# A change to a kernel

A Trainium2 kernel in raw Bass. Each change is traced through the code before it is run; then its result is given, and at the end why.

## The inputs

From the reference program:

~~~python
kernel_name = 'mk_conv_preact_d1_conv_nchw256_r2_aa4662'
_drawn_inputs = setup_inputs
def setup_inputs(seed: int=0):
    np.random.seed(seed)
    _w = jnp.asarray
    def _rec_inputs():
        import jax
        import jax.numpy as jnp
        _gk = jax.random.key(seed)
        x = -8.268e-05 + 0.9999 * jax.random.normal(jax.random.fold_in(_gk, 1), (32, 128, 56, 56), jnp.float32)
        return x
    x = _rec_inputs()
    def _L0_conv_setup():
        import jax, jax.numpy as jnp
        import numpy as np
        EPS = 0.0001
        def _zca_forward(x, weight, bias, groups=16):
            N, C, H, W = x.shape
            G = groups
            c = C // G
            M = N * H * W
            xf = jnp.transpose(x, (1, 0, 2, 3)).reshape(C, M)
            mu = jnp.mean(xf, axis=1, keepdims=True)
            xc = xf - mu
            xg = xc.reshape(G, c, M)
            cov = jnp.einsum('gim,gjm->gij', xg, xg) / M
            cov = cov + EPS * jnp.eye(c, dtype=x.dtype)
            e, v = jnp.linalg.eigh(cov)
            inv_sqrt = jax.lax.rsqrt(e)
            proj = jnp.einsum('gik,gk,gjk->gij', v, inv_sqrt, v)
            xw = jnp.einsum('gij,gjm->gim', proj, xg).reshape(C, M)
            out = xw * weight + bias
            return jnp.transpose(out.reshape(C, N, H, W), (1, 0, 2, 3))
        key = jax.random.key(seed)
        k1, k2 = jax.random.split(key)
        N, C, H, W = (32, 128, 56, 56)
        x = jax.random.normal(k1, (N, C, H, W), dtype=jnp.float32)
        weight = jax.random.uniform(k2, (C, 1), dtype=jnp.float32)
        bias = jnp.zeros((C, 1), dtype=jnp.float32)
        return {'x': x, 'weight': weight, 'bias': bias}
    _L0_conv_all = _L0_conv_setup()
    _L0_conv_in = {k: v for k, v in _L0_conv_all.items() if k in ('weight', 'bias')}
    del _L0_conv_all
    return {'x': x, 'L0_conv_weight': _L0_conv_in['weight'], 'L0_conv_bias': _L0_conv_in['bias']}
def setup_inputs(seed=0):
    import zlib
    import numpy as np
    out = dict(_drawn_inputs(seed))
    spreads = {'L0_conv_bias': (0.0, 0.1)}
    factors = {}
    for name, (base, spread) in spreads.items():
        noise = np.random.default_rng([zlib.crc32(name.encode()), seed]).standard_normal(out[name].shape)
        drawn = base * np.exp(spread * noise) if base else spread * noise
        out[name] = jnp.asarray(drawn.astype(out[name].dtype))
    for name, factor in factors.items():
        out[name] = (out[name] * factor).astype(out[name].dtype)
    return out
~~~

## The kernel

This version passes the check below.

~~~python
from contextlib import ExitStack
import numpy as np
import concourse.bass as bass
from concourse import mybir
ALU = mybir.AluOpType
ACT = mybir.ActivationFunctionType
AX = mybir.AxisListType
F32 = mybir.dt.float32
F16 = mybir.dt.float16
P = 128
N, C, HW = 32, 128, 56 * 56
CG = 8
GROUPS = C // CG
GN = 4
TILES = N * CG // P
SAMPLES = N // TILES
RING = 3
GN_EPS, ZCA_EPS = 1e-5, 1e-4
Y_SCALE = 256.0
TRACE = 8.002
BN = 448
BN_CHUNKS = HW // BN
SPLIT = 784
SPLITS = TILES * HW // SPLIT
LOW = 392
LOWS = TILES * HW // LOW
APPLY = 448
APPLY_CHUNKS = TILES * HW // APPLY
REST = HW % P
QUADS = TILES * (HW // (4 * P)) + 1
QT = HW // (4 * P)
HALF_SLOTS = 28
POLY = [(5.140391, -5.1224), (2.54983, -0.6431659), (2.47836, -0.6337678), (2.319821, -0.6127667),
        (2.036406, -0.5746435), (1.707804, -0.5293551), (1.528766, -0.5040983), (1.500535, -0.5000757)]
ITERS = len(POLY)
HOP_MU, HOP_COV = 0, 1
HOP_M = [None] + [2 * k + 1 for k in range(1, ITERS)]
HOP_YUZ = [2 * k + 2 for k in range(ITERS)]
HOP_T = 2 * ITERS + 1
HOP_V, HOP_ROOT, HOP_TURN = HOP_T + 1, HOP_T + 2, HOP_T + 3
HOPS = HOP_T + 4
READS = HOPS - 1
STAT_OPS = 12
MEAN_OPS = 3
POOL_OPS = 5
TAIL_OPS = 5
HOP_AT = [2] + [3 + k for k in range(1, HOP_TURN)] + [25]
GRAM_READ_AT = 5
STAT_MEAN_AT, STAT_VAR_AT = 13, 15
DVE_LAG = 4
BN_AT = [0, 1, 2, 3, 5, 6, 7, 8, 9, 10, 12, 13, 14, 15]
LOW_AT = [3 + (3 * p) // 2 for p in range(LOWS)]
QUAD_AT = [3 + 2 * q for q in range(QUADS)]
COLS = {}
_at = 0
for _name, _w in (("ident", P), ("avg", P), ("bmask", P), ("ones", P), ("gmask", 64), ("sel", CG),
                  ("e16", 2 * CG), ("expand", P), ("eps", CG), ("eye2", 2 * CG), ("eye15", CG),
                  ("ai", 2 * CG * ITERS)):
    COLS[_name] = (_at, _at + _w)
    _at += _w
CONST_COLS = _at
def constants():
    k = np.zeros((P, CONST_COLS), np.float32)
    p = np.arange(P)
    def put(name, a):
        lo, hi = COLS[name]
        k[:a.shape[0], lo:hi] = a
    put("ident", np.eye(P))
    put("avg", (p[:, None] // GN == p[None] // GN) / GN)
    put("bmask", p[:, None] // CG == p[None] // CG)
    put("ones", np.ones((P, P)))
    ch, part = p // 2, p % 2
    put("gmask", (ch[:, None] // CG == np.arange(64)[None] // CG) * np.where(part == 1, 1.0, 2.0)[:, None]
        / (N * HW * Y_SCALE ** 2))
    put("sel", ch[:, None] % CG == np.arange(CG)[None])
    e = (p[:, None] % CG == np.arange(CG)[None]) / (N * Y_SCALE)
    put("e16", np.concatenate([e, -2.0 * e], 1))
    put("expand", p[None] % CG == np.arange(CG)[:, None])
    eye = np.eye(CG)
    put("eps", eye * (ZCA_EPS / TRACE))
    put("eye2", np.concatenate([eye, eye], 1))
    put("eye15", 1.5 * eye)
    put("ai", np.concatenate([eye * a for a, b in POLY for _ in range(2)], 1))
    return k
def zca_residual(nc: bass.Bass, x: bass.AP, weight: bass.AP, bias: bass.AP, const: bass.AP, out: bass.AP):
    with ExitStack() as ctx:
        def sb(name, shape, dt=F32):
            return ctx.enter_context(nc.sbuf_tensor(name, shape, dt))
        def ps(name, shape, dt=F32):
            return ctx.enter_context(nc.psum_tensor(name, shape, dt))
        def sem(name):
            return ctx.enter_context(nc.semaphore(name))
        x_ring = sb("x_ring", [P, RING, TILES, HW])
        hl_ring = sb("hl_ring", [P, RING, TILES, HW, 2], F16)
        out_buf = sb("out_buf", [P, TILES, HW])
        hl_t = sb("hl_t", [P, 3, 4 * P, 2], F16)
        cst = sb("cst", [P, CONST_COLS])
        wb8 = sb("wb8", [CG, 2, GROUPS])
        wb = sb("wb", [P, GROUPS, 3])
        wb_g = sb("wb_g", [P, 3])
        bn = sb("bn", [P, TILES, BN_CHUNKS, 6])
        mv = sb("mv", [P, RING, TILES, 2])
        dev = sb("dev", [P, RING, TILES])
        var = sb("var", [P, TILES])
        vareps = sb("vareps", [P, TILES])
        root = sb("root", [P, TILES])
        rec = sb("rec", [P, TILES])
        scale = sb("scale", [P, RING, TILES])
        y_mul = sb("y_mul", [P, RING, TILES])
        neg_mean = sb("neg_mean", [P, RING, TILES])
        y_add = sb("y_add", [P, RING, TILES])
        dr = sb("dr", [P, TILES])
        drs = sb("drs", [P, 1])
        e_dr = sb("e_dr", [P, RING, 2 * CG])
        mu = sb("mu", [P, 2 * CG])
        g_masked = sb("g_masked", [P, 64])
        g_red = sb("g_red", [P, CG])
        cov = sb("cov", [CG, CG])
        pp = sb("pp", [CG, 2 * CG])
        yuz = sb("yuz", [CG, 3 * CG])
        tz = sb("tz", [CG, CG])
        res = sb("res", [CG, CG])
        zx = sb("zx", [CG, P])
        rmu = sb("rmu", [P, CG])
        pmu = sb("pmu", [P, 1])
        shift = sb("shift", [P, 1])
        pb = sb("pb", [P, P])
        rw = sb("rw", [P, TILES])
        a_mat = sb("a_mat", [P, TILES, P])
        a_hi = sb("a_hi", [P, RING, TILES, P], F16)
        a_lo = sb("a_lo", [P, RING, TILES, P], F16)
        fin_mul = sb("fin_mul", [P, RING, TILES])
        fin_add = sb("fin_add", [P, RING, TILES])
        ps_apply = ps("ps_apply", [P, 3, 512])
        ps_turn = ps("ps_turn", [P, 2, 512])
        ps_gram = ps("ps_gram", [P, 512])
        ps_small = ps("ps_small", [P, 512])
        ps_stat = ps("ps_stat", [P, 512])
        x_landed = [[sem(f"x_landed_{r}_{s}") for s in range(TILES)] for r in range(RING)]
        out_stored = [sem(f"out_stored_{s}") for s in range(TILES)]
        const_landed = sem("const_landed")
        wb_product = sem("wb_product")
        wb_ready = sem("wb_ready")
        bn_done = sem("bn_done")
        stat_step = sem("stat_step")
        stat_mm = sem("stat_mm")
        root_done = sem("root_done")
        y_ready = sem("y_ready")
        h_ready = sem("h_ready")
        l_ready = sem("l_ready")
        turned = sem("turned")
        turn_copied = sem("turn_copied")
        gram_done = sem("gram_done")
        gram_masked = sem("gram_masked")
        gram_reduced = sem("gram_reduced")
        solve_mm = sem("solve_mm")
        solve_read = sem("solve_read")
        cov_copied = sem("cov_copied")
        res_copied = sem("res_copied")
        tail_step = sem("tail_step")
        a_hi_ready = sem("a_hi_ready")
        a_lo_ready = sem("a_lo_ready")
        applied = sem("applied")
        out_ready = sem("out_ready")
        mean_step = sem("mean_step")
        pool_tail = sem("pool_tail")
        passed = sem("passed")
        x_dram = x.rearrange("(s n) (g c) h w -> g s n c (h w)", s=TILES, c=CG)
        out_dram = out.rearrange("(s n) (g c) h w -> g s n c (h w)", s=TILES, c=CG)
        def k_(name, rows=P):
            lo, hi = COLS[name]
            return cst[0:rows, lo:hi]
        ai = k_("ai", CG)
        s_mu = ps_small[:, 0:16]
        s_cov = ps_small[0:CG, 16:24]
        s_mm = ps_small[0:CG, 24:40]
        s_yuz = ps_small[0:CG, 56:80]
        s_t = ps_small[0:CG, 80:88]
        s_v = ps_small[0:CG, 88:96]
        s_zx = ps_small[0:CG, 96:224]
        s_root = ps_small[:, 224:232]
        s_mean = ps_stat[:, 0:2]
        s_var = ps_stat[:, 2:4]
        s_turn = ps_small[:, 256:512]
        s_wb = ps_small[:, 128:160]
        def wait_apart(eng, semaphore, value):
            eng.wait_ge(semaphore, value)
            eng.sem_inc(passed, 1)
        def ring_of(g, slot, c):
            return (APPLY_CHUNKS * slot + c) % 3
        def in_step(lo, i, hi=GROUPS):
            return not isinstance(i, int) or lo <= i < hi
        def pipeline(eng, step, first, loop_lo, loop_hi, last):
            for i in range(first, loop_lo):
                step(i, i % RING, (i + 1) // RING)
            with eng.Fori(0, (loop_hi - loop_lo) // RING) as trip:
                for u in range(RING):
                    step(trip * RING + (loop_lo + u), (loop_lo + u) % RING, trip + (loop_lo + u + 1) // RING)
            for i in range(loop_hi, last + 1):
                step(i, i % RING, (i + 1) // RING)
        FULL_LO, FULL_HI = 3, 3 + RING * 4
        LAST = GROUPS + 1
        assert FULL_HI + 1 <= GROUPS
        block = ctx.enter_context(nc.Block())
        @block.sync
        def _(sp):
            def load(g, slot, s):
                sp.dma_start(x_ring[:, slot, s, :], x_dram[g, s]).then_inc(x_landed[slot][s], 16)
            for s in range(TILES):
                load(0, 0, s)
            sp.dma_start(cst[:], const).then_inc(const_landed, 16)
            with nc.allow_non_contiguous_dma(reason="256 channel scalars, once"):
                sp.dma_start(wb8[:, 0, :], weight.rearrange("(g j) o -> j (g o)", j=CG)).then_inc(const_landed, 16)
                sp.dma_start(wb8[:, 1, :], bias.rearrange("(g j) o -> j (g o)", j=CG)).then_inc(const_landed, 16)
            for g in range(1, RING):
                for s in range(TILES):
                    load(g, g, s)
            def step(i, slot, visit):
                for s in range(TILES):
                    if in_step(0, i, GROUPS - RING):
                        sp.wait_ge(l_ready, LOWS * i + LOWS // TILES * (s + 1))
                        load(i + RING, slot, s)
                    if in_step(2, i, GROUPS + 2):
                        sp.wait_ge(out_ready, APPLY_CHUNKS * (i - 2) + APPLY_CHUNKS // TILES * (s + 1))
                        sp.dma_start(out_dram[i - 2, s], out_buf[:, s, :]).then_inc(out_stored[s], 16)
            pipeline(sp, step, 0, FULL_LO, FULL_LO + RING * 3, LAST)
            for s in range(TILES):
                sp.wait_ge(out_stored[s], 16 * GROUPS)
        @block.gpsimd
        def _(pool):
            def split(g, slot):
                wait_apart(pool, stat_step, STAT_OPS * (g + 1))
                for a in range(SPLITS + 1):
                    if a < SPLITS:
                        if a % (SPLITS // TILES) == 0 and (not isinstance(g, int) or g >= RING):
                            tiles = a // (SPLITS // TILES) + 1
                            wait_apart(pool, applied, APPLY_CHUNKS * (g - RING) + APPLY_CHUNKS // TILES * tiles)
                        y, h, by, plus = piece(slot, a)
                        nc.gpsimd.tensor_scalar(h, y, by, plus, ALU.mult, ALU.add).then_inc(h_ready, 1)
                    if a > 0:
                        y, h, by, plus = piece(slot, a - 1)
                        wait_apart(pool, h_ready, SPLITS * g + a)
                        nc.gpsimd.tensor_scalar(y, y, by, plus, ALU.mult, ALU.add).then_inc(y_ready, 1)
                    if a < MEAN_OPS:
                        mean_of_channels(g, slot, a)
                    if a == MEAN_OPS and in_step(0, g - 1):
                        tail_begin(g - 1, (slot - 1) % RING)
            def piece(slot, a):
                s, b = divmod(a, SPLITS // TILES)
                px = slice(b * SPLIT, (b + 1) * SPLIT)
                return (x_ring[:, slot, s, px], hl_ring[:, slot, s, px, 1],
                        y_mul[:, slot, s:s + 1], y_add[:, slot, s:s + 1])
            def mean_of_channels(g, slot, a):
                if a > 0:
                    wait_apart(pool, mean_step, MEAN_OPS * g + a)
                if a == 0:
                    ins = nc.gpsimd.tensor_tensor(dr[:], dev[:, slot], y_mul[:, slot], ALU.mult)
                if a == 1:
                    ins = nc.gpsimd.tensor_tensor(drs[:], dr[:, 0:1], dr[:, 1:2], ALU.add)
                if a == 2:
                    ins = nc.gpsimd.tensor_scalar(e_dr[:, slot], k_("e16"), drs[:, 0:1], None, ALU.mult)
                ins.then_inc(mean_step, 1)
            def tail_begin(g, slot):
                nc.gpsimd.tensor_copy(wb_g[:], wb[:, bass.ds(g, 1), :].rearrange("p a b -> p (a b)")).then_inc(pool_tail, 1)
                wait_apart(pool, pool_tail, POOL_OPS * g + 1)
                nc.gpsimd.tensor_scalar(rw[:], y_mul[:, slot], wb_g[:, 1:2], None, ALU.mult).then_inc(pool_tail, 1)
                nc.gpsimd.tensor_scalar(fin_mul[:, slot], scale[:, slot], 1.0, None, ALU.mult).then_inc(pool_tail, 1)
            def tail_end(g, slot):
                wait_apart(pool, tail_step, TAIL_OPS * (g + 1))
                nc.gpsimd.tensor_scalar(shift[:], pmu[:], wb_g[:, 0:1], wb_g[:, 2:3],
                                        ALU.mult, ALU.add).then_inc(pool_tail, 1)
                wait_apart(pool, pool_tail, POOL_OPS * g + 4)
                nc.gpsimd.tensor_scalar(fin_add[:, slot], neg_mean[:, slot], -1.0, shift[:, 0:1],
                                        ALU.mult, ALU.add).then_inc(pool_tail, 1)
            pool.wait_ge(wb_ready, 1)
            pool.wait_ge(const_landed, 48)
            def step(i, slot, visit):
                if in_step(0, i):
                    split(i, slot)
                elif in_step(0, i - 1):
                    tail_begin(i - 1, (slot - 1) % RING)
                if in_step(0, i - 1):
                    tail_end(i - 1, (slot - 1) % RING)
            pipeline(pool, step, -1, FULL_LO, FULL_HI, LAST)
        @block.vector
        def _(dve):
            def stats_rows(g, slot):
                wait_apart(dve, bn_done, TILES * BN_CHUNKS * (g + 1))
                for s in range(TILES):
                    nc.vector.bn_aggr(mv[:, slot, s, :], bn[:, s].rearrange("p b k -> p (b k)")).then_inc(stat_step, 1)
            def stats_mean(g, slot):
                dve.wait_ge(stat_mm, 2 * g + 1)
                nc.vector.tensor_tensor(dev[:, slot], mv[:, slot, :, 0], s_mean, ALU.subtract).then_inc(stat_step, 1)
                dve.wait_ge(stat_step, STAT_OPS * g + 3)
                for s in range(TILES):
                    d = dev[:, slot, s:s + 1]
                    nc.vector.scalar_tensor_tensor(out=var[:, s:s + 1], in0=d, scalar=d, in1=mv[:, slot, s, 1:2],
                                                   op0=ALU.mult, op1=ALU.add).then_inc(stat_step, 1)
                nc.vector.tensor_tensor(neg_mean[:, slot], dev[:, slot], mv[:, slot, :, 0],
                                        ALU.subtract).then_inc(stat_step, 1)
            def stats_var(g, slot):
                dve.wait_ge(stat_mm, 2 * g + 2)
                nc.vector.tensor_scalar(vareps[:], s_var, GN_EPS, 0.25 / Y_SCALE ** 2,
                                        ALU.add, ALU.mult).then_inc(stat_step, 1)
            def stats_end(g, slot, part):
                if part == 0:
                    dve.wait_ge(root_done, g + 1)
                    nc.vector.reciprocal(rec[:], root[:]).then_inc(stat_step, 1)
                if part == 1:
                    dve.wait_ge(stat_step, STAT_OPS * g + 8)
                    for s in range(TILES):
                        nc.vector.scalar_tensor_tensor(out=scale[:, slot, s:s + 1], in0=vareps[:, s:s + 1],
                                                       scalar=rec[:, s:s + 1], in1=root[:, s:s + 1],
                                                       op0=ALU.mult, op1=ALU.add).then_inc(stat_step, 1)
                if part == 2:
                    dve.wait_ge(stat_step, STAT_OPS * g + 10)
                    nc.vector.reciprocal(y_mul[:, slot], scale[:, slot]).then_inc(stat_step, 1)
                    dve.wait_ge(stat_step, STAT_OPS * g + 11)
                    nc.vector.tensor_tensor(y_add[:, slot], neg_mean[:, slot], y_mul[:, slot],
                                            ALU.mult).then_inc(stat_step, 1)
            def low_part(g, slot, p):
                if p % (LOWS // SPLITS) == 0:
                    dve.wait_ge(y_ready, SPLITS * g + p // (LOWS // SPLITS) + 1)
                s, b = divmod(p, LOWS // TILES)
                px = slice(b * LOW, (b + 1) * LOW)
                hl = hl_ring[:, slot, s, px]
                nc.vector.tensor_tensor(hl[:, :, 0], x_ring[:, slot, s, px], hl[:, :, 1],
                                        ALU.subtract).then_inc(l_ready, 1)
            def gram_masked_blocks(g):
                dve.wait_ge(gram_done, QUADS * (g + 1))
                nc.vector.tensor_tensor(g_masked[:], ps_gram[:, 0:64], k_("gmask"),
                                        ALU.mult).then_inc(gram_masked, 1)
            def gram_sum(g):
                dve.wait_ge(gram_masked, g + 1)
                nc.vector.tensor_reduce(g_red[:], g_masked[:].rearrange("p (n i) -> p i n", i=CG),
                                        AX.X, ALU.add).then_inc(gram_reduced, 1)
            def read_hop(g, slot, k):
                if k == HOP_COV:
                    dve.wait_ge(solve_mm, HOPS * g + k + 1)
                    nc.vector.scalar_tensor_tensor(out=cov[:], in0=s_cov, scalar=0.5 / TRACE, in1=k_("eps", CG),
                                                   op0=ALU.mult, op1=ALU.add).then_inc(cov_copied, 1)
                    dve.wait_ge(cov_copied, g + 1)
                    twice = cov[:].unsqueeze(1).broadcast_to([CG, 2, CG])
                    nc.vector.tensor_copy(yuz[:, 0:2 * CG].rearrange("p (a b) -> p a b", a=2), twice)
                    nc.vector.tensor_copy(yuz[:, 2 * CG:], k_("eye2", CG)[:, 0:CG])
                    nc.vector.scalar_tensor_tensor(out=pp[:].rearrange("p (a b) -> p a b", a=2), in0=twice,
                                                   scalar=POLY[0][1],
                                                   in1=ai[:, 0:2 * CG].rearrange("p (a b) -> p a b", a=2),
                                                   op0=ALU.mult, op1=ALU.add).then_inc(solve_read, 1)
                if k in HOP_M[1:]:
                    it = HOP_M.index(k)
                    dve.wait_ge(solve_mm, HOPS * g + k + 1)
                    nc.vector.scalar_tensor_tensor(out=pp[:], in0=s_mm, scalar=POLY[it][1],
                                                   in1=ai[:, 2 * CG * it:2 * CG * (it + 1)],
                                                   op0=ALU.mult, op1=ALU.add).then_inc(solve_read, 1)
                if k == HOP_V:
                    dve.wait_ge(solve_mm, HOPS * g + k + 1)
                    nc.vector.scalar_tensor_tensor(out=res[:], in0=s_v, scalar=-0.5, in1=k_("eye15", CG),
                                                   op0=ALU.mult, op1=ALU.add).then_inc(res_copied, 1)
                if k == HOP_ROOT:
                    dve.wait_ge(solve_mm, HOPS * g + k + 1)
                    nc.vector.tensor_tensor(pb[:].rearrange("p (n c) -> p n c", c=CG),
                                            s_root.unsqueeze(1).broadcast_to([P, SAMPLES, CG]),
                                            k_("bmask").rearrange("p (n c) -> p n c", c=CG),
                                            ALU.mult).then_inc(tail_step, 1)
                    nc.vector.tensor_tensor(rmu[:], s_root, mu[:, 0:CG], ALU.mult).then_inc(tail_step, 1)
                    dve.wait_ge(pool_tail, POOL_OPS * g + 2)
                    dve.wait_ge(tail_step, TAIL_OPS * g + 2)
                    for s in range(TILES):
                        nc.vector.scalar_tensor_tensor(out=a_mat[:, s], in0=pb[:], scalar=rw[:, s:s + 1],
                                                       in1=k_("ident"), op0=ALU.mult,
                                                       op1=ALU.add).then_inc(tail_step, 1)
                    nc.vector.tensor_reduce(pmu[:], rmu[:], AX.X, ALU.add).then_inc(tail_step, 1)
                if k == HOP_TURN:
                    dve.wait_ge(a_hi_ready, g + 1)
                    nc.vector.tensor_tensor(a_lo[:, slot].rearrange("p s c -> p (s c)"), s_turn,
                                            a_hi[:, slot].rearrange("p s c -> p (s c)"),
                                            ALU.subtract).then_inc(solve_read, 1)
            dve.wait_ge(wb_product, 1)
            nc.vector.tensor_scalar(wb[:, :, 0], s_wb[:, 0:GROUPS], -1.0 / TRACE ** 0.5, None, ALU.mult)
            nc.vector.tensor_scalar(wb[:, :, 1], s_wb[:, 0:GROUPS], 1.0 / (Y_SCALE * TRACE ** 0.5), None, ALU.mult)
            nc.vector.tensor_copy(wb[:, :, 2], s_wb[:, GROUPS:2 * GROUPS]).then_inc(wb_ready, 1)
            dve.wait_ge(wb_ready, 1)
            def step(i, slot, visit):
                nslot = (slot + 1) % RING
                for j in range(HALF_SLOTS):
                    if j - DVE_LAG in HOP_AT and in_step(0, i - 1):
                        read_hop(i - 1, (slot - 1) % RING, HOP_AT.index(j - DVE_LAG))
                    elif j - DVE_LAG + HALF_SLOTS in HOP_AT and in_step(0, i - 2):
                        read_hop(i - 2, (slot - 2) % RING, HOP_AT.index(j - DVE_LAG + HALF_SLOTS))
                    if in_step(0, i - 1):
                        if j == GRAM_READ_AT:
                            gram_masked_blocks(i - 1)
                        if j == GRAM_READ_AT + 1:
                            gram_sum(i - 1)
                    if j in LOW_AT and in_step(0, i):
                        low_part(i, slot, LOW_AT.index(j))
                    if j in BN_AT and in_step(0, i + 1):
                        s, b = divmod(BN_AT.index(j), BN_CHUNKS)
                        if b == 0:
                            dve.wait_ge(x_landed[nslot][s], 16 * (visit + 1))
                        nc.vector.bn_stats(bn[:, s, b, :],
                                           x_ring[:, nslot, s, b * BN:(b + 1) * BN]).then_inc(bn_done, 1)
                    if in_step(0, i + 1):
                        if j == STAT_MEAN_AT + DVE_LAG - 1:
                            stats_rows(i + 1, nslot)
                        if j == STAT_MEAN_AT + DVE_LAG + 1:
                            stats_mean(i + 1, nslot)
                        if j == STAT_VAR_AT + DVE_LAG + 1:
                            stats_var(i + 1, nslot)
                        if 0 <= j - (STAT_VAR_AT + DVE_LAG + 3) < 3:
                            stats_end(i + 1, nslot, j - (STAT_VAR_AT + DVE_LAG + 3))
            pipeline(dve, step, -1, FULL_LO, FULL_HI, LAST)
        @block.scalar
        def _(act):
            def stats_root(g, slot):
                act.wait_ge(stat_step, STAT_OPS * g + 7)
                nc.scalar.activation(root[:], vareps[:], ACT.Sqrt).then_inc(root_done, 1)
            def copy_turned(g, slot, q):
                act.wait_ge(turned, QUADS * g + q + 1)
                before = q - 3 if q >= 3 else max(b for b in range(QUADS) if b % 3 == q % 3) - QUADS
                if before >= 0 or not isinstance(g, int) or g > 0:
                    act.wait_ge(gram_done, QUADS * g + before + 1)
                rows, cols = (P, 4 * P) if q < QUADS - 1 else (REST, TILES * P)
                dst = hl_t[0:rows, q % 3, 0:cols].rearrange("p c k -> p (c k)").bitcast(F32)
                nc.scalar.copy(dst, ps_turn[0:rows, q % 2, 0:cols]).then_inc(turn_copied, 1)
            def finish(g, slot, c):
                s, b = divmod(c, APPLY_CHUNKS // TILES)
                if b == 0:
                    act.wait_ge(pool_tail, POOL_OPS * (g + 1))
                    if not isinstance(g, int) or g > 0:
                        act.wait_ge(out_stored[s], 16 * g)
                act.wait_ge(applied, APPLY_CHUNKS * g + c + 1)
                bank = ring_of(g, slot, c)
                nc.scalar.activation(out_buf[:, s, b * APPLY:(b + 1) * APPLY], ps_apply[:, bank, 0:APPLY],
                                     ACT.Identity, bias=fin_add[:, slot, s:s + 1],
                                     scale=fin_mul[:, slot, s:s + 1]).then_inc(out_ready, 1)
            def read_hop(g, slot, k):
                def copy(dst, src):
                    act.wait_ge(solve_mm, HOPS * g + k + 1)
                    nc.scalar.copy(dst, src).then_inc(solve_read, 1)
                if k == HOP_MU:
                    copy(mu[:], s_mu)
                if k in HOP_YUZ[:-1]:
                    copy(yuz[:], s_yuz)
                if k == HOP_YUZ[-1]:
                    copy(yuz[:, 2 * CG:], s_yuz[:, 2 * CG:])
                if k == HOP_T:
                    copy(tz[:], s_t)
                if k == HOP_V:
                    act.wait_ge(res_copied, g + 1)
                    copy(zx[:], s_zx)
                if k == HOP_TURN:
                    act.wait_ge(solve_mm, HOPS * g + k + 1)
                    nc.scalar.copy(a_hi[:, slot].rearrange("p s c -> p (s c)"), s_turn).then_inc(a_hi_ready, 1)
            def step(i, slot, visit):
                for j in range(HALF_SLOTS):
                    if j in HOP_AT and in_step(0, i - 1):
                        read_hop(i - 1, (slot - 1) % RING, HOP_AT.index(j))
                    if j == STAT_VAR_AT + 2 and in_step(0, i + 1):
                        stats_root(i + 1, (slot + 1) % RING)
                    if j % 2 == 1 and in_step(0, i - 2):
                        finish(i - 2, (slot - 2) % RING, j // 2)
                    if j - 1 in QUAD_AT and in_step(0, i):
                        copy_turned(i, slot, QUAD_AT.index(j - 1))
                    if j == 0 and in_step(0, i - 1):
                        copy_turned(i - 1, (slot - 1) % RING, QUADS - 1)
            pipeline(act, step, -1, FULL_LO, FULL_HI, LAST)
        @block.tensor
        def _(pe):
            def product(out_, lhsT, rhs, start=True, stop=True):
                return nc.tensor.matmul(out_, lhsT, rhs, start=start, stop=stop, skip_group_check=True)
            def turn(g, slot, q):
                s = min(q // QT, TILES - 1)
                end = min((q - s * QT + 1) * 4 * P, HW) if q < QUADS - 1 else HW
                low = LOWS * g + LOWS // TILES * s + (end - 1) // LOW + 1
                if q < QUADS - 1:
                    pe.wait_ge(l_ready, low)
                else:
                    wait_apart(pe, l_ready, low)
                for b in range(4 if q < QUADS - 1 else TILES):
                    if q < QUADS - 1:
                        s, px, n = q // QT, (q % QT * 4 + b) * P, P
                    else:
                        s, px, n = b, HW - REST, REST
                    words = hl_ring[:, slot, s, px:px + n].rearrange("p c k -> p (c k)").bitcast(F32)
                    ins = nc.tensor.transpose(ps_turn[0:n, q % 2, b * P:(b + 1) * P], words, k_("ident"))
                ins.then_inc(turned, 1)
            def gram(g, q):
                pe.wait_ge(turn_copied, QUADS * g + q + 1)
                if q == 0 and (not isinstance(g, int) or g > 0):
                    pe.wait_ge(gram_masked, g)
                full = q < QUADS - 1
                rows, blocks = (P, 4) if full else (REST, TILES)
                for b in range(blocks):
                    for half in range(2):
                        pair = hl_t[0:rows, q % 3, b * P + half * 64:b * P + half * 64 + 64]
                        first = q == 0 and b == 0 and half == 0
                        last = not full and b == blocks - 1 and half == 1
                        ins = product(ps_gram[:, 0:64], pair.rearrange("p c k -> p (c k)"), pair[:, :, 1],
                                      start=first, stop=last)
                ins.then_inc(gram_done, 1)
            def apply(g, slot, c):
                s, b = divmod(c, APPLY_CHUNKS // TILES)
                if c == 0:
                    pe.wait_ge(solve_read, READS * (g + 1))
                if not isinstance(g, int) or APPLY_CHUNKS * g + c >= 3:
                    pe.wait_ge(out_ready, APPLY_CHUNKS * g + c - 2)
                hl = hl_ring[:, slot, s, b * APPLY:(b + 1) * APPLY]
                dst = ps_apply[:, ring_of(g, slot, c), 0:APPLY]
                product(dst, a_hi[:, slot, s], hl[:, :, 1], True, False)
                product(dst, a_hi[:, slot, s], hl[:, :, 0], False, False)
                product(dst, a_lo[:, slot, s], hl[:, :, 1], False, True).then_inc(applied, 1)
            def hop(g, slot, k):
                y, u, z = yuz[:, 0:CG], yuz[:, CG:2 * CG], yuz[:, 2 * CG:]
                p_, pt = pp[:, 0:CG], pp[:, CG:]
                ins = None
                if k != HOP_TURN and (not isinstance(g, int) or READS * g + k > 0):
                    wait_apart(pe, solve_read, READS * g + k)
                if k == HOP_MU:
                    wait_apart(pe, mean_step, MEAN_OPS * (g + 1))
                    ins = product(s_mu, k_("ones"), e_dr[:, slot])
                if k == HOP_COV:
                    wait_apart(pe, gram_reduced, g + 1)
                    product(s_cov, k_("sel"), g_red[:], True, False)
                    product(s_cov, g_red[:], k_("sel"), False, False)
                    ins = product(s_cov, mu[0:1, 0:CG], mu[0:1, CG:], False, True)
                if k in HOP_M[1:]:
                    product(s_mm[:, 0:CG], z, y)
                    ins = product(s_mm[:, CG:], y, z)
                if k in HOP_YUZ:
                    if k != HOP_YUZ[-1]:
                        product(s_yuz[:, 0:CG], u, p_)
                        product(s_yuz[:, CG:2 * CG], p_, u)
                    ins = product(s_yuz[:, 2 * CG:], pt, z)
                if k == HOP_T:
                    ins = product(s_t, cov[:], z)
                if k == HOP_V:
                    product(s_v, z, tz[:])
                    ins = product(s_zx, z, k_("expand", CG))
                if k == HOP_ROOT:
                    ins = product(s_root, zx[:], res[:])
                if k == HOP_TURN:
                    wait_apart(pe, tail_step, TAIL_OPS * g + 4)
                    for s in range(TILES):
                        ins = nc.tensor.transpose(s_turn[:, s * P:(s + 1) * P], a_mat[:, s], k_("ident"))
                ins.then_inc(solve_mm, 1)
            pe.wait_ge(const_landed, 48)
            product(s_wb, k_("expand", CG), wb8[:].rearrange("p a g -> p (a g)")).then_inc(wb_product, 1)
            pe.wait_ge(wb_ready, 1)
            def step(i, slot, visit):
                for j in range(HALF_SLOTS):
                    if j in HOP_AT and in_step(0, i - 1):
                        hop(i - 1, (slot - 1) % RING, HOP_AT.index(j))
                    if j in (STAT_MEAN_AT, STAT_VAR_AT) and in_step(0, i + 1):
                        g, nslot = i + 1, (slot + 1) % RING
                        if j == STAT_MEAN_AT:
                            wait_apart(pe, stat_step, STAT_OPS * g + 2)
                            product(s_mean, k_("avg"), mv[:, nslot, :, 0]).then_inc(stat_mm, 1)
                        else:
                            wait_apart(pe, stat_step, STAT_OPS * g + 5)
                            product(s_var, k_("avg"), var[:]).then_inc(stat_mm, 1)
                    if j % 2 == 0 and in_step(0, i - 2):
                        apply(i - 2, (slot - 2) % RING, j // 2)
                    if j in QUAD_AT and in_step(0, i):
                        q = QUAD_AT.index(j)
                        turn(i, slot, q)
                        if q > 0:
                            gram(i, q - 1)
                    if j == 1 and in_step(0, i - 1):
                        gram(i - 1, QUADS - 1)
            pipeline(pe, step, -1, FULL_LO, FULL_HI, LAST)
_INS = ["x", "L0_conv_weight", "L0_conv_bias"]
_OUTS = [((N, C, 56, 56), "float32")]
def kernel(**inputs):
    import numpy as _np
    import concourse.bacc as _bacc
    from concourse import mybir as _mybir
    from concourse.bass_utils import run_bass_kernel_spmd as _run
    nc = _bacc.Bacc("TRN2", target_bir_lowering=False, num_devices=1)
    arrays, args = {}, []
    for name in _INS:
        a = _np.ascontiguousarray(inputs[name])
        arrays[f"in_{name}_dram"] = a
        args.append(nc.dram_tensor(f"in_{name}_dram", a.shape, _mybir.dt.from_np(a.dtype), kind="ExternalInput").ap())
    a = constants()
    arrays["const_dram"] = a
    args.append(nc.dram_tensor("const_dram", a.shape, _mybir.dt.from_np(a.dtype), kind="ExternalInput").ap())
    for i, (shape, dtype) in enumerate(_OUTS):
        dt = _mybir.dt.from_np(_np.dtype(dtype))
        args.append(nc.dram_tensor(f"out_{i}_dram", shape, dt, kind="ExternalOutput").ap())
    zca_residual(nc, *args)
    r = _run(nc, [arrays], core_ids=[0])
    return r.results[0]["out_0_dram"]
~~~

## The check

Each version is built for the chip and then run in the instruction-level simulator with its race detector on. The run must end, and the outputs must be finite and agree with the reference within bounds. A version can fail by a data race, a semaphore race, a deadlock, NaN or inf, wrong values, a read of memory that it has not written, or a refusal by the build. The simulator fills memory that was never written with NaN and refuses most reads of bytes that still belong to an earlier tile. The race detector takes semaphore waits and drains, with what follows from them, as order. Queue order serves between TensorE's matmuls and transposes, except in the row-tile case below; on another engine it does not order a compute instruction's write after an earlier compute instruction's read, whatever the distance. It also counts as data races, when nothing orders them, two engines on one PSUM bank and 32-partition quadrant, reads included; two matmuls from different row tiles of one tiling mode into one bank and quadrant; and two Pool instructions in which different Q7 cores both read or both write the same 16 partitions, the cores being counted from each operand's start partition. A wait on an engine's compute instruction covers its earlier compute instructions. Most reads of SBUF or PSUM bytes last written under another tensor's name are refused, padding included.

## Change 1, to the kernel above

~~~diff
--- before.py
+++ after.py
@@ -42,7 +42,7 @@
 READS = HOPS - 1
 STAT_OPS = 12
 MEAN_OPS = 3
-POOL_OPS = 5
+POOL_OPS = 2
 TAIL_OPS = 5
 HOP_AT = [2] + [3 + k for k in range(1, HOP_TURN)] + [25]
 GRAM_READ_AT = 5
@@ -97,7 +97,7 @@
         cst = sb("cst", [P, CONST_COLS])
         wb8 = sb("wb8", [CG, 2, GROUPS])
         wb = sb("wb", [P, GROUPS, 3])
-        wb_g = sb("wb_g", [P, 3])
+        wb_g = sb("wb_g", [P, RING, 3])
         bn = sb("bn", [P, TILES, BN_CHUNKS, 6])
         mv = sb("mv", [P, RING, TILES, 2])
         dev = sb("dev", [P, RING, TILES])
@@ -125,7 +125,7 @@
         pmu = sb("pmu", [P, 1])
         shift = sb("shift", [P, 1])
         pb = sb("pb", [P, P])
-        rw = sb("rw", [P, TILES])
+        rw = sb("rw", [P, RING, TILES])
         a_mat = sb("a_mat", [P, TILES, P])
         a_hi = sb("a_hi", [P, RING, TILES, P], F16)
         a_lo = sb("a_lo", [P, RING, TILES, P], F16)
@@ -163,6 +163,7 @@
         applied = sem("applied")
         out_ready = sem("out_ready")
         mean_step = sem("mean_step")
+        shift_step = sem("shift_step")
         pool_tail = sem("pool_tail")
         passed = sem("passed")
         x_dram = x.rearrange("(s n) (g c) h w -> g s n c (h w)", s=TILES, c=CG)
@@ -261,17 +262,9 @@
                     ins = nc.gpsimd.tensor_scalar(e_dr[:, slot], k_("e16"), drs[:, 0:1], None, ALU.mult)
                 ins.then_inc(mean_step, 1)
             def tail_begin(g, slot):
-                nc.gpsimd.tensor_copy(wb_g[:], wb[:, bass.ds(g, 1), :].rearrange("p a b -> p (a b)")).then_inc(pool_tail, 1)
+                nc.gpsimd.tensor_copy(wb_g[:, slot], wb[:, bass.ds(g, 1), :].rearrange("p a b -> p (a b)")).then_inc(pool_tail, 1)
                 wait_apart(pool, pool_tail, POOL_OPS * g + 1)
-                nc.gpsimd.tensor_scalar(rw[:], y_mul[:, slot], wb_g[:, 1:2], None, ALU.mult).then_inc(pool_tail, 1)
-                nc.gpsimd.tensor_scalar(fin_mul[:, slot], scale[:, slot], 1.0, None, ALU.mult).then_inc(pool_tail, 1)
-            def tail_end(g, slot):
-                wait_apart(pool, tail_step, TAIL_OPS * (g + 1))
-                nc.gpsimd.tensor_scalar(shift[:], pmu[:], wb_g[:, 0:1], wb_g[:, 2:3],
-                                        ALU.mult, ALU.add).then_inc(pool_tail, 1)
-                wait_apart(pool, pool_tail, POOL_OPS * g + 4)
-                nc.gpsimd.tensor_scalar(fin_add[:, slot], neg_mean[:, slot], -1.0, shift[:, 0:1],
-                                        ALU.mult, ALU.add).then_inc(pool_tail, 1)
+                nc.gpsimd.tensor_scalar(rw[:, slot], y_mul[:, slot], wb_g[:, slot, 1:2], None, ALU.mult).then_inc(pool_tail, 1)
             pool.wait_ge(wb_ready, 1)
             pool.wait_ge(const_landed, 48)
             def step(i, slot, visit):
@@ -279,8 +272,6 @@
                     split(i, slot)
                 elif in_step(0, i - 1):
                     tail_begin(i - 1, (slot - 1) % RING)
-                if in_step(0, i - 1):
-                    tail_end(i - 1, (slot - 1) % RING)
             pipeline(pool, step, -1, FULL_LO, FULL_HI, LAST)
         @block.vector
         def _(dve):
@@ -367,7 +358,7 @@
                     dve.wait_ge(pool_tail, POOL_OPS * g + 2)
                     dve.wait_ge(tail_step, TAIL_OPS * g + 2)
                     for s in range(TILES):
-                        nc.vector.scalar_tensor_tensor(out=a_mat[:, s], in0=pb[:], scalar=rw[:, s:s + 1],
+                        nc.vector.scalar_tensor_tensor(out=a_mat[:, s], in0=pb[:], scalar=rw[:, slot, s:s + 1],
                                                        in1=k_("ident"), op0=ALU.mult,
                                                        op1=ALU.add).then_inc(tail_step, 1)
                     nc.vector.tensor_reduce(pmu[:], rmu[:], AX.X, ALU.add).then_inc(tail_step, 1)
@@ -427,7 +418,8 @@
             def finish(g, slot, c):
                 s, b = divmod(c, APPLY_CHUNKS // TILES)
                 if b == 0:
-                    act.wait_ge(pool_tail, POOL_OPS * (g + 1))
+                    if s == 0:
+                        act.wait_ge(shift_step, 3 * (g + 1))
                     if not isinstance(g, int) or g > 0:
                         act.wait_ge(out_stored[s], 16 * g)
                 act.wait_ge(applied, APPLY_CHUNKS * g + c + 1)
@@ -453,6 +445,13 @@
                 if k == HOP_TURN:
                     act.wait_ge(solve_mm, HOPS * g + k + 1)
                     nc.scalar.copy(a_hi[:, slot].rearrange("p s c -> p (s c)"), s_turn).then_inc(a_hi_ready, 1)
+                    act.wait_ge(tail_step, TAIL_OPS * (g + 1))
+                    nc.scalar.activation(shift[:], pmu[:], ACT.Identity, bias=wb_g[:, slot, 2:3],
+                                         scale=wb_g[:, slot, 0:1]).then_inc(shift_step, 1)
+                    nc.scalar.copy(fin_mul[:, slot], scale[:, slot]).then_inc(shift_step, 1)
+                    act.wait_ge(shift_step, 3 * g + 1)
+                    nc.scalar.activation(fin_add[:, slot], neg_mean[:, slot], ACT.Identity, bias=shift[:],
+                                         scale=-1.0).then_inc(shift_step, 1)
             def step(i, slot, visit):
                 for j in range(HALF_SLOTS):
                     if j in HOP_AT and in_step(0, i - 1):
~~~

### Trace

1. Hunks in order.
 - `POOL_OPS` goes from 5 to 2.
 - `wb_g` and `rw` gain a RING axis.
 - Semaphore `shift_step` is new.
 - `tail_begin` writes `wb_g[:, slot]` and `rw[:, slot]` and loses `fin_mul`. `tail_end` and its `tail_step` wait go, as does its call in Pool's `step`.
 - DVE's `a_mat` op reads `rw[:, slot, s:s + 1]`.
 - `finish` waits on `shift_step` `3 * (g + 1)` at s = 0 only, no longer on `pool_tail`.
 - ACT's HOP_TURN gains a `tail_step` wait and three ops writing `shift`, `fin_mul[:, slot]` and `fin_add[:, slot]`, with a `shift_step` wait before the third.

2. Counts. Pool increments `pool_tail` twice per group: the copy gives 2g+1 and `rw` gives 2g+2. For g=0 the waits are 1 (Pool) and 2 (DVE); for g=7, 15 and 16; for g=15, 31 and 32. No wait uses the old total, since `finish` was its only reader. ACT increments `shift_step` three times: g=0 reaches 3, g=7 reaches 24, g=15 reaches 48. The inner wait `3 * g + 1` is met by the `shift` op itself. `tail_step` still counts pb, rmu, two a_mat and pmu, so 5(g+1) means that pmu has landed. Each of these semaphores has one incrementing engine, with waits cumulative on it.

3. Operands. `wb_g[:, slot]` is [128,3], matching the rearranged `wb` slice. `rw[:, slot]` is [128,2]. On ACT, bias and scale are [128,1] fp32 pointer operands in SBUF, which the Trainium skill's ScalarE page allows ("ScalarE: Activation LUTs": immediates or per-partition pointers). `scale=-1.0` is an immediate. No new operand is in PSUM. SBUF grows by 40 bytes per partition; the large buffers sum to about 188 KiB against about 208 usable.

4. Values. Old shift = pmu·wb0 + wb2; the new activation computes scale·in + bias with the same two columns. Old fin_add = −neg_mean + shift, and so is the new one. fin_mul is a copy of scale. Does DVE use the right `rw` slot? HOP_ROOT is k=19, `HOP_AT` gives 22, and DVE takes it at j=26, so it is the `i - 1` branch with `(slot - 1) % RING`. Pool's `tail_begin(g - 1, (slot - 1) % RING)` names the same slot.

5. Do the new ACT reads see finished writes? ACT waits for `tail_step` 5(g+1). DVE's fifth op follows `dve.wait_ge(pool_tail, POOL_OPS * g + 2)`, so Pool's copy into `wb_g` has landed. `scale(g)` and `neg_mean(g)` were written earlier on DVE and are covered by the same wait. `shift` has `act.wait_ge(shift_step, 3 * g + 1)` before its reader. `fin_mul` and `fin_add` have the 3(g+1) wait before chunk 0; chunk 7 is later on the same queue and needs no second wait.

6. Can that wait hang? PE's HOP_TURN already needed `tail_step` 5g+4, and ACT has waited for its `solve_mm`. DVE issues the pmu reduction straight after the a_mat pair with no wait between. DVE's earlier needs of ACT in that step, `root_done` from ACT j=17 among them, come before ACT's j=25. DVE also needs Pool's 2g+2, issued in split(g+1) at a=3, after `applied` waits for group g−2, which PE serves one step earlier. No cycle.

7. `neg_mean` is now read later than before. ACT reads group g in step g+1 at j=25; DVE overwrites the slot with group g+3 in step g+2 at j=18. The preceding `root_done` wait, for group g+2, comes from ACT j=17 of step g+1, which is before the read, so it does not serve. Does anything else? At j=8 of step g+2 DVE waits for `solve_mm` `HOPS * (g+1) + 2`. PE's HOP_COV hop waited for `solve_read` READS·(g+1)+1, whose last increment is ACT's mu copy of group g+1 at j=2 of step g+2. That copy is after fin_add(g) on ACT, and a wait on an engine's compute instruction covers its earlier compute instructions. With g=0, the write of group 3 follows mu(1), which follows fin_add(0). With g=12, mu(13) stands before the write of group 15. Ordered.

8. `scale(g+3)` is written at j=23 of step g+2, later than that same wait, and also behind `root_done` g+4. `pmu(g+1)` is written at HOP_ROOT of g+1, behind `solve_mm` of that group, hence after mu(g+1) and shift(g).

9. ACT against itself. The check grants no order to a write after an earlier read by queue alone. `shift(g+1)` is written in step g+2 at j=25, while fin_add(g) read `shift` in step g+1. In between, finish(g, 0) at j=1 waits for 3(g+1), the increment of fin_add(g) itself. That closes it. `fin_mul` slot of g is last read by finish(g, 13) in step g+2 at j=27 and rewritten for g+3 in step g+4 at j=25. At j=1 of step g+4 the wait for 3(g+3) is met by fin_add(g+2) of step g+3 at j=25, later than that read. `fin_add` fares the same.

10. Pool can now run ahead, as `tail_step` no longer holds it. Does `wb_g` or `rw` get overwritten early? tail_begin(g+3) sits in split(g+4) at a=3. At a=0 Pool waited for `applied` 14(g+1)+7. PE had then waited for `out_ready` 14(g+1)+4, which is ACT's finish of group g+1 and follows shift(g). The same PE instructions waited for READS·(g+2), including DVE's a_lo after its rw(g) read. First reuse: tail_begin(3) in split(4) waits for 21. The middle case, tail_begin(8), waits for 91. The last, tail_begin(15), has no split of its own, but split(15) waited at a=4 for 14·12+14=182, so finish(12) had begun, as had everything before it. Closed.

11. Other writes that lean on the removed wait: `e_dr[:, slot]` and `hl_ring` follow `applied` for the group three back, and groups 0 to 2 use fresh slots. `dr` and `drs` are ordered by `mean_step`. DVE reads `y_mul(g)` inputs no differently, and Pool's `y_mul(g)` read precedes `pool_tail` 2g+2, which DVE waits for in step g+1 before rewriting it in step g+2. `pb` and `rmu` for g+1 follow `solve_mm`, which carries a_lo(g). Pool's own rewrite of `wb_g` is after the next groups' `pool_tail` waits.

12. PSUM: the added ACT ops touch SBUF only, so they create no bank pair. `s_turn` is read by ACT before `a_hi_ready` and by DVE after it, as printed.

13. Weighing: no fault was found. The riskiest new access is ACT's read of `neg_mean[:, slot]` against DVE's rewrite three groups on, closed by `dve.wait_ge(solve_mm, HOPS * g + k + 1)` at HOP_COV through ACT's mu copy. Next is the single `shift` buffer, closed by `act.wait_ge(shift_step, 3 * (g + 1))`. The version is expected to pass.

Verdict before the run: it passes the check (chance of passing: 91 in 100).

### Result

The version passed the check.

## Why change 1 passed

A near version failed with a data race:

~~~text
RaceCondition: Single-core race (core 0)
WRITE(wb_g) without proper synchronization with prior op READ(wb_g) which is Activation instruction #40, but this WRITE is only synchronized with Activation instructions through #31.
Prior Instruction I-1737 : ACT Activation wait:S[tail_step]>=5 out=[dt.float32@shift_set:[[1, 128], [1, 1]]] in=[dt.float32@pmu_set:[[1, 128], [1, 1]], dt.float32@wb_g_set+2:[[3, 128], [1, 1]], dt.float32@wb_g_set:[[3, 128], [1, 1]], 0] func=ActivationFunctionType.Identity  update:S[shift_step]++1
Current Instruction I-353 :  PL TensorCopy out=[dt.float32@wb_g_set:[[3, 128], [1, 3]]] in=[dt.float32@wb_set+3:[[48, 128], [1, 3]]]  update:S[pool_tail]++1
~~~

From that version to this one (the hunks that bear on the fault; 4 others are left out):

~~~diff
--- before.py
+++ after.py
@@ -98,5 +98,5 @@
         wb8 = sb("wb8", [CG, 2, GROUPS])
         wb = sb("wb", [P, GROUPS, 3])
-        wb_g = sb("wb_g", [P, 3])
+        wb_g = sb("wb_g", [P, RING, 3])
         bn = sb("bn", [P, TILES, BN_CHUNKS, 6])
         mv = sb("mv", [P, RING, TILES, 2])
@@ -263,8 +263,7 @@
                 ins.then_inc(mean_step, 1)
             def tail_begin(g, slot):
-                nc.gpsimd.tensor_copy(wb_g[:], wb[:, bass.ds(g, 1), :].rearrange("p a b -> p (a b)")).then_inc(pool_tail, 1)
+                nc.gpsimd.tensor_copy(wb_g[:, slot], wb[:, bass.ds(g, 1), :].rearrange("p a b -> p (a b)")).then_inc(pool_tail, 1)
                 wait_apart(pool, pool_tail, POOL_OPS * g + 1)
-                nc.gpsimd.tensor_scalar(rw[:], y_mul[:, slot], wb_g[:, 1:2], None, ALU.mult).then_inc(pool_tail, 1)
-                nc.gpsimd.tensor_scalar(fin_mul[:, slot], scale[:, slot], 1.0, None, ALU.mult).then_inc(pool_tail, 1)
+                nc.gpsimd.tensor_scalar(rw[:, slot], y_mul[:, slot], wb_g[:, slot, 1:2], None, ALU.mult).then_inc(pool_tail, 1)
             pool.wait_ge(wb_ready, 1)
             pool.wait_ge(const_landed, 48)
@@ -449,7 +447,8 @@
                     nc.scalar.copy(a_hi[:, slot].rearrange("p s c -> p (s c)"), s_turn).then_inc(a_hi_ready, 1)
                     act.wait_ge(tail_step, TAIL_OPS * (g + 1))
-                    nc.scalar.activation(shift[:], pmu[:], ACT.Identity, bias=wb_g[:, 2:3],
-                                         scale=wb_g[:, 0:1]).then_inc(shift_step, 1)
-                    act.wait_ge(shift_step, 2 * g + 1)
+                    nc.scalar.activation(shift[:], pmu[:], ACT.Identity, bias=wb_g[:, slot, 2:3],
+                                         scale=wb_g[:, slot, 0:1]).then_inc(shift_step, 1)
+                    nc.scalar.copy(fin_mul[:, slot], scale[:, slot]).then_inc(shift_step, 1)
+                    act.wait_ge(shift_step, 3 * g + 1)
                     nc.scalar.activation(fin_add[:, slot], neg_mean[:, slot], ACT.Identity, bias=shift[:],
                                          scale=-1.0).then_inc(shift_step, 1)
~~~

The weak point is Pool running ahead. With `tail_end` gone, its `wait_apart(pool, tail_step, TAIL_OPS * (g + 1))` no longer holds the next `tail_begin` behind the tail work, and ACT now reads `wb_g` for `shift`.

The near version kept one `wb_g`. Its message pairs ACT I-1737, waiting on `tail_step` >= 5 (group 0), with Pool I-353, which copies from `wb_set+3` (group 1). Pool was ordered only through ACT #31, and the read is #40. No `applied` wait helps there, because `split` skips it for the first three groups.

This version writes `wb_g[:, slot]`, so group 1 takes other bytes. The first reuse is group 3 in `split(4)`. At a=0 that call passes `wait_apart(pool, applied, ...)` with 14·1+7 = 21. Apply chunk 6 of group 1 had waited for `out_ready` 18, an ACT finish of group 1, which comes after ACT's `shift` of group 0. The message states the rule: a write needs synchronization with the prior read on another engine. The slots supply distance, and the `applied` wait supplies order at reuse.

`neg_mean` and `scale` are closed by DVE's `solve_mm` wait at `HOP_COV`, which carries ACT's later `mu` copy.

The trace in hindsight. The forecast was right. Step 10 decided it: the values 21, 91 and 182 recount correctly, and each lies behind an ACT finish later than the `wb_g` read being overwritten. Step 7 closes the moved `neg_mean` read (ACT j=25 of one step, DVE j=18 of the next) through the `mu` copy at j=2. Step 9 closes ACT's reuse of the single `shift`. The final ranking put `neg_mean` first, though the near run shows `wb_g` was the access that broke; step 10 had already covered it. The pass settles the simulator's view of the orders and counts. A chip run is not run.

To carry over. When a helper engine loses a wait because its work moved elsewhere, list the buffers it still writes. For each, find the wait that orders the next write of the same slot after the moved read, starting with the first groups, where guarded waits are skipped.
